# A change to a kernel

A Trainium2 kernel in raw Bass. Each change is traced through the code before it is run; then its result is given, and at the end why.

## The inputs

From the reference program:

~~~python
kernel_name = 'mk_adaln_ffn_d1_seqx_r2_eb3615'
_drawn_inputs = setup_inputs
def setup_inputs(seed: int=0):
    np.random.seed(seed)
    _w = jnp.asarray
    def _rec_inputs():
        import jax
        import jax.numpy as jnp
        _rk = jax.random.key(seed)
        x = -0.0003929 + 0.9999 * jax.random.normal(jax.random.fold_in(_rk, 1), (4, 1024, 512), jnp.float32)
        _lenS = 1024 - jax.random.randint(jax.random.fold_in(_rk, 7), (4,), 0, max(1, 1024 // 4) + 1, jnp.int32)
        _lenS2 = 1024 - jax.random.randint(jax.random.fold_in(_rk, 8), (4,), 0, max(1, 1024 // 4) + 1, jnp.int32)
        itok_B_0_63 = jax.random.randint(jax.random.fold_in(_rk, 11), (4,), 0, 64, jnp.int32)
        return (x, itok_B_0_63)
    x, itok_B_0_63 = _rec_inputs()
    def _L0_cond_setup():
        import jax, jax.numpy as jnp
        import numpy as np
        NUM_CATEGORIES = 64
        INPUT_DIM = 512
        HIDDEN_DIM = 512
        B = 128
        S = 64
        key = jax.random.key(seed)
        kx, kc, kw = jax.random.split(key, 3)
        x = jax.random.normal(kx, (B, S, INPUT_DIM), dtype=jnp.float32)
        cat_ids = jax.random.randint(kc, (B,), 0, NUM_CATEGORIES, dtype=jnp.int32)
        W = 0.02 * jax.random.normal(kw, (NUM_CATEGORIES, INPUT_DIM, HIDDEN_DIM), dtype=jnp.float32)
        b = jnp.zeros((NUM_CATEGORIES, HIDDEN_DIM), dtype=jnp.float32)
        return {'x': x, 'cat_ids': cat_ids, 'W': W, 'b': b}
    _L0_cond_all = _L0_cond_setup()
    _L0_cond_in = {k: v for k, v in _L0_cond_all.items() if k in ('W', 'b')}
    del _L0_cond_all
    def _L0_ffn_setup():
        import math
        import jax, jax.numpy as jnp
        import numpy as np
        B, S, D, F, E = (8, 1024, 512, 2048, 8)
        CAPACITY_FACTOR = 1.0
        key = jax.random.key(seed)
        k1, k2, k3, k4 = jax.random.split(key, 4)
        x = jax.random.normal(k1, (B, S, D), dtype=jnp.float32)
        Wr = jax.random.normal(k2, (D, E), dtype=jnp.float32) * (1.0 / math.sqrt(D))
        W1 = jax.random.normal(k3, (E, D, F), dtype=jnp.float32) * (1.0 / math.sqrt(D))
        W2 = jax.random.normal(k4, (E, F, D), dtype=jnp.float32) * (1.0 / math.sqrt(F))
        return {'x': x, 'Wr': Wr, 'W1': W1, 'W2': W2}
    _L0_ffn_all = _L0_ffn_setup()
    _L0_ffn_in = {k: v for k, v in _L0_ffn_all.items() if k in ('Wr', 'W1', 'W2')}
    del _L0_ffn_all
    return {'x': x, 'itok_B_0_63': itok_B_0_63, 'L0_cond_W': _L0_cond_in['W'], 'L0_cond_b': _L0_cond_in['b'], 'L0_ffn_Wr': _L0_ffn_in['Wr'], 'L0_ffn_W1': _L0_ffn_in['W1'], 'L0_ffn_W2': _L0_ffn_in['W2']}
def setup_inputs(seed=0):
    import zlib
    import numpy as np
    out = dict(_drawn_inputs(seed))
    spreads = {'L0_cond_b': (0.0, 0.1)}
    factors = {}
    for name, (base, spread) in spreads.items():
        noise = np.random.default_rng([zlib.crc32(name.encode()), seed]).standard_normal(out[name].shape)
        drawn = base * np.exp(spread * noise) if base else spread * noise
        out[name] = jnp.asarray(drawn.astype(out[name].dtype))
    for name, factor in factors.items():
        out[name] = (out[name] * factor).astype(out[name].dtype)
    return out
~~~

## The kernel

This version passes the check below. Parts that the changes do not touch are left out, as marked.

~~~python
# ... lines 1 to 7 stand in the diff
    ACTF = mybir.ActivationFunctionType
    AX = mybir.AxisListType
    P = 128
    TOKENS, D = x.shape
    E = w_r.shape[1]
    F = w_1.shape[2]
    CATS = cond_w.shape[0]
    BATCH = cat.shape[1]
    CAP = TOKENS // E
    DK = D // P
    CH = 512
    TPC = CH // P
    NCH = TOKENS // CH
    NT = TOKENS // P
    CPB = NCH // BATCH
    SB = CAP // P
# ... lines 24 to 43 stand in the diff
    NG = CAP // G
    NQ = P // G
    ctx = ExitStack()
    with ctx:
        def sb(name, shape, dt):
            return ctx.enter_context(nc.sbuf_tensor(name, shape, dt))
        def sem(name):
            return ctx.enter_context(nc.semaphore(name))
        stage = sb("stage", [P, 4, DK, CH], f32)
        with nc.sbuf_tensor("x_more", [P, 2, DK, CH], f32) as x_more:
            pass
        w1s = [sb(f"w1_split{n}", [P, 2, DK, CH], f32r) for n in (1, 0)][::-1]
# ... lines 56 to 62 stand in the diff
        logits_t = sb("logits_t", [P, 2, CH], f32)
        ident = sb("ident", [P, P], f32)
        iota_c = sb("iota_c", [P, CAP], f16)
        before = sb("before", [P, P], bf16)
# ... lines 67 to 71 left out
        cat_sb = sb("cat_sb", [1, BATCH], mybir.dt.int32)
# ... lines 73 to 101 left out
        p_all = sb("p_all", [P, E, SB], f32)
        p_cur = sb("p_cur", [P, SB], f32)
        y_ps = ctx.enter_context(nc.psum_tensor("y_ps", [P, SB, D], f32))
# ... lines 105 to 110 stand in the diff
        idx_ps = y_ps[:, 1, 0:NQ * E * SB].rearrange("p (q e s) -> p q e s", q=NQ, e=E)
        m_ps = y_ps[:, 3, 0:DK * E].rearrange("p (m e) -> p m e", m=DK)
        bias_ps = y_ps[:, 3, DK * E:DK * E + 1]
        turn_ps = tp_ps[:, 0, :]
# ... lines 115 to 117 left out
        s_brow = [sem(f"bias_rows{b}_loaded") for b in range(BATCH)]
        s_x0 = [sem(f"first_xt_block{k}") for k in range(DK)]
        s_w0 = [sem(f"first_cond_block{k}") for k in range(DK)]
        s_stage = [sem(f"stage{n}_full") for n in range(4)]
        s_xin = [s_stage[2], s_stage[3], sem("xt_in2_full"), sem("xt_in3_full")]
        s_mask = sem("masks_made")
# ... lines 124 to 128 left out
        s_xhi = sem("xt_hi_done")
        s_xlo = sem("xt_lo_done")
        s_whi = sem("cond_hi_done")
        s_wlo = sem("cond_lo_done")
        s_lt = sem("logits_t_done")
# ... lines 134 to 141 left out
        s_dve = sem("vector_chain")
        s_acc = sem("acc_full")
        s_accf = sem("acc_free")
        s_hlast = sem("last_h_stored")
        s_hst = [sem(f"h_stored{n}") for n in range(2)]
        s_xrow = sem("x_rows_loaded")
        s_drop = sem("dropped_rows_written")
        s_idx = sem("tables_ready")
        s_spread = sem("slots_spread")
        s_quart = sem("quarter_tables_ready")
        s_hq = sem("h_quarters_gathered")
        s_hhi = sem("hidden_hi_done")
# ... lines 154 to 156 left out
        s_w2lo = sem("w2_lo_done")
# ... lines 158 to 163 left out
        s_hg = [sem(f"h_gathered{n}") for n in range(SB)]
        s_rows = sem("h_rows_here")
        s_xg = sem("x_gathered")
        s_put = sem("scattered")
        A_LOADS = [BATCH, BATCH - 1, 1, 2]
        w1_v = w_1.rearrange("e (k p) f -> p e k f", p=P)
        w2_v = w_2.rearrange("e (q k p) d -> p (e q) k d", p=P, k=DK)
        xt_v = x_t.rearrange("(k p) n -> p k n", p=P)
        h_parts = h_rows.rearrange("n (a d) -> (n a) d", a=NQ)
# ... lines 173 to 179 stand in the diff
                sp.dma_start(stage[:, slot, :, :],
                             w1_v[:, bass.ds(e, 1), :, q * CH:(q + 1) * CH].rearrange("p o k f -> p (o k) f")
                             ).then_inc(s_stage[slot], 16)
            def load_w2(n, slot):
                sp.dma_start(stage[:, 2 + slot, :, :],
                             w2_v[:, bass.ds(n, 1), :, :].rearrange("p o k d -> p (o k) d")
# ... lines 186 to 192 stand in the diff
                sp.dma_start(stage[:, 1, k, :], cond_view(0)[:, k, :]).then_inc(s_w0[k], 16)
            def load_cond_wt(b):
                sp.dma_start(stage[:, 0, :, :], cond_wt[bass.ds(cats[b], 1), :, :].rearrange(
# ... lines 196 to 207 stand in the diff
                sp.dma_start(b_col[:, b, :], cond_b[bass.ds(cats[b], 1), :].rearrange("o (p k) -> p (o k)", p=P)
                             ).then_inc(s_const, 16)
            def load_next_xt(c):
                sp.wait_ge(s_xlo, DK + 2 * (c - 4))
                sp.wait_ge(s_lt, c - 3)
                load_xt(c)
            load_xt(2)
            sp.wait_ge(s_wlo, DK)
            sp.dma_start(stage[:, 1, :, :], cond_view(1)).then_inc(s_stage[1], 16)
            load_xt(3)
            sp.wait_ge(s_turn, 1)
            load_cond_wt(1)
            load_bias_rows(1)
            for b in range(2, BATCH):
                load_next_xt(CPB * b)
                load_next_xt(CPB * b + 1)
                sp.wait_ge(s_turn, b)
                load_cond_wt(b)
                sp.wait_ge(s_wlo, DK * b)
                sp.dma_start(stage[:, 1, :, :], cond_view(b)).then_inc(s_stage[1], 16)
                load_bias_rows(b)
            sp.wait_ge(s_xlo, DK + 2 * (NCH - 4))
            sp.wait_ge(s_lt, NCH - 3)
            load_w2(0, 0)
            sp.wait_ge(s_turn, BATCH)
            load_w1(0, 0, 0)
            sp.wait_ge(s_wlo, DK * BATCH)
            load_w1(0, 1, 1)
            sp.wait_ge(s_xlo, DK + 2 * (NCH - 3))
            sp.wait_ge(s_lt, NCH - 2)
            load_w2(1, 1)
            for t in range(TPC):
                sp.wait_ge(s_accf, TPC * (NCH - 1) + t + 1)
                sp.dma_start(h_v[:, NCH - 1, t, :], rows[:, (NCH - 1) % 2, t, :]).then_inc(s_hlast, 16)
            def load_x_rows(e):
                sp.dma_start(b_rows[:, :, :], x_v[:, bass.ds(e, 1), :, :].rearrange("p o t d -> p (o t) d")
                             ).then_inc(s_xrow, 16)
            def load_later(e, q):
                later = q + 2
                sp.wait_ge(s_w1lo, e * (2 * QN) + 2 * (q + 1))
                load_w1(e + later // QN, later % QN, q % 2)
                sp.wait_ge(s_w2lo, e * (2 * QN) + 2 * (q + 1))
                load_w2(e * QN + later, q % 2)
# ... lines 251 to 268 stand in the diff
            nc.gpsimd.memset(zeros[:, :], 0.0).then_inc(s_mask, 1)
            nc.gpsimd.memset(wr32[:, :, :], 0.0).then_inc(s_wr0, 1)
            nc.gpsimd.memset(m32[:, :, :, :], 0.0).then_inc(s_wr0, 1)
            nc.gpsimd.memset(ident[:, :], 0.0).then_inc(s_mask, 1)
            nc.gpsimd.memset(before[:, :], 1.0).then_inc(s_mask, 1)
            nc.gpsimd.memset(payload[:, :, :], 1.0).then_inc(s_mask, 1)
            nc.gpsimd.memset(count[:, 0, :], 0.0).then_inc(s_mask, 1)
            pool.wait_ge(s_mask, 6)
            nc.gpsimd.affine_select(out=ident[:, :], in_=ident[:, :], compare_op=ALU.not_equal, fill=1.0,
                                    base=0, pattern=[[-1, P]], channel_multiplier=1).then_inc(s_mask, 1)
            nc.gpsimd.affine_select(out=before[:, :], in_=before[:, :], compare_op=ALU.is_gt, fill=0.0,
                                    base=0, pattern=[[1, P]], channel_multiplier=-1).then_inc(s_mask, 1)
            nc.gpsimd.iota(iota_c[:, :], pattern=[[1, CAP]], base=0, channel_multiplier=0,
                           allow_small_or_imprecise_dtypes=True).then_inc(s_mask, 1)
            nc.gpsimd.iota(first_e[:, :, :], pattern=[[0, TPB], [-1, E]], base=E, channel_multiplier=0,
                           allow_small_or_imprecise_dtypes=True).then_inc(s_mask, 1)
            nc.gpsimd.iota(payload[:, :, 0], pattern=[[1, NT]], base=0, channel_multiplier=0,
                           allow_small_or_imprecise_dtypes=True).then_inc(s_mask, 1)
            nc.gpsimd.iota(payload[:, :, 1], pattern=[[0, NT]], base=0, channel_multiplier=1,
                           allow_small_or_imprecise_dtypes=True).then_inc(s_mask, 1)
            pool.wait_ge(s_mask, 12)
            nc.gpsimd.tensor_copy(spread_w[:, :, :, :], ident[:, :].rearrange("p (q g) -> p q g", q=NQ)
                                  .unsqueeze(2).to_broadcast([P, NQ, NQ, G])).then_inc(s_mask, 1)
            for c in range(NCH - 1):
                pool.wait_ge(s_accf, TPC * (c + 1))
                pool.dma_start(h_v[:, c, :, :], rows[:, c % 2, :, :]).then_inc(s_hst[c % 2], 16)
            def gather(which, source, e, done):
                for s in range(SB):
                    pool.indirect_dma_start(
                        out=rows[:, which, s, :], out_offset=None, in_=source,
                        in_offset=bass.IndirectOffsetOnAxis(ap=tok_all[:, e, s:s + 1], axis=0),
                        bounds_check=TOKENS - 1, oob_is_err=False).then_inc(done[s], 16)
            def gather_quarters(e):
                for t in range(NG):
                    pool.indirect_dma_start(
                        out=h_quart[:, t * P:(t + 1) * P], out_offset=None, in_=h_parts,
                        in_offset=bass.IndirectOffsetOnAxis(ap=idx_all[:, e, t:t + 1], axis=0),
                        bounds_check=NQ * TOKENS - 1, oob_is_err=False).then_inc(s_hq, 16)
            pool.wait_ge(s_idx, 1)
# ... lines 308 to 318 stand in the diff
                if e + 2 < E:
                    pool.wait_ge(s_tp, DK * (e + 2))
                    gather_quarters(e + 2)
                pool.wait_ge(s_xrow, 16 * (e + 1))
                for t in range(BATCH):
                    pool.indirect_dma_start(
                        out=out, out_offset=bass.IndirectOffsetOnAxis(ap=drop_all[:, BATCH * e + t:BATCH * e + t + 1],
                                                                      axis=0),
                        in_=b_rows[:, t, :], in_offset=None,
                        bounds_check=TOKENS - 1, oob_is_err=False).then_inc(s_drop, 16)
                for s in range(SB):
                    pool.wait_ge(s_y, SB * e + s + 2)
                    pool.indirect_dma_start(
                        out=out, out_offset=bass.IndirectOffsetOnAxis(ap=put_all[:, e, s:s + 1], axis=0),
# ... lines 333 to 339 stand in the diff
        def _(act):
            def split_xt(c, h):
# ... lines 342 to 348 stand in the diff
            def split_first(k):
                act.wait_ge(s_x0[k], 16)
                nc.scalar.activation(xts[:, 0, HI, k, :], stage[:, 2, k, :], ACTF.Copy).then_inc(s_xhi, 1)
            def split_cond(b, k):
                if b == 0:
                    act.wait_ge(s_w0[k], 16)
                else:
                    act.wait_ge(s_stage[1], 16 * b)
                if b >= 2:
                    act.wait_ge(s_acc, TPC * CPB * (b - 1))
                nc.scalar.activation(w2s[:, b % 2, HI, k, :], stage[:, 1, k, :], ACTF.Copy
                                     ).then_inc(s_whi, 1)
            def copy_turned(b):
# ... lines 362 to 364 left out
                nc.scalar.activation(logits_t[:, 1, :], turn_ps, ACTF.Copy).then_inc(s_turnc, 1)
            def copy_logits(c):
                act.wait_ge(s_mcopy, c // CPB + 1)
                act.wait_ge(s_lt, c + 1)
                nc.scalar.activation(logits_t[:, c % 2, :], turn_ps, ACTF.Identity,
                                     bias=bias_g[:, (c // CPB) % 2:(c // CPB) % 2 + 1]).then_inc(s_ltc, 1)
            def exps(b):
                act.wait_ge(s_diff, b + 1)
                nc.scalar.activation(expo[:, :, :], diff[:, :, :], ACTF.Exp).then_inc(s_exp, 1)
            def split_w1(half, stage_count, slot):
                act.wait_ge(s_stage[slot], stage_count)
                ks = slice(2 * half, 2 * half + 2)
                nc.scalar.activation(w1s[slot][:, HI, ks, :], stage[:, slot, ks, :], ACTF.Copy
                                     ).then_inc(s_w1hi, 1)
            def split_w2(half, stage_count, slot):
                act.wait_ge(s_stage[2 + slot], stage_count)
                ks = slice(2 * half, 2 * half + 2)
                nc.scalar.activation(w2s[:, slot, HI, ks, :], stage[:, 2 + slot, ks, :], ACTF.Copy
# ... lines 383 to 394 stand in the diff
                for b in range(1, BATCH):
                    for k in range(DK):
                        if SPLIT_W[b][k] == n:
                            split_cond(b, k)
                if n in M_TURN:
                    copy_turned(M_TURN.index(n))
                if n in ROUTE:
                    copy_logits(ROUTE.index(n))
                if n in CHOOSE:
# ... lines 404 to 412 stand in the diff
            for k in range(DK):
                split_xe(k, 0, k, y_ps[:, k, :])
            with act.Fori(0, E // 2) as pair:
                for par in range(2):
                    for j in range(FT):
# ... lines 418 to 434 stand in the diff
            def then(ins):
                chained[0] += 1
                ins.then_inc(s_dve, 1)
                dve.wait_ge(s_dve, chained[0])
            def split_xt(c, h):
                dve.wait_ge(s_xhi, DK + 2 * (c - 1) + h + 1)
                ks = slice(2 * h, 2 * h + 2)
                nc.vector.tensor_tensor(xts[:, c % 4, LO, ks, :], x_in[c % 4][:, ks, :],
                                        xts[:, c % 4, HI, ks, :].bitcast(f32), ALU.subtract).then_inc(s_xlo, 1)
            def split_first(k):
                dve.wait_ge(s_xhi, k + 1)
                nc.vector.tensor_tensor(xts[:, 0, LO, k, :], stage[:, 2, k, :],
                                        xts[:, 0, HI, k, :].bitcast(f32), ALU.subtract).then_inc(s_xlo, 1)
            def split_cond(b, k):
                dve.wait_ge(s_whi, DK * b + k + 1)
                nc.vector.tensor_tensor(w2s[:, b % 2, LO, k, :], stage[:, 1, k, :],
                                        w2s[:, b % 2, HI, k, :].bitcast(f32), ALU.subtract).then_inc(s_wlo, 1)
            def copy_m(b):
                dve.wait_ge(s_m, b + 1)
                if b >= 2:
                    dve.wait_ge(s_ltc, CPB * (b - 1))
                nc.vector.tensor_copy(m32[:, b % 2, :, 0:E], m_ps)
                nc.vector.tensor_copy(bias_g[:, b % 2:b % 2 + 1], bias_ps).then_inc(s_mcopy, 1)
            def store_h(c, t):
                n = TPC * c + t
                if t == 0 and c >= 2:
                    dve.wait_ge(s_hst[c % 2], 16 * (c // 2))
# ... lines 462 to 470 stand in the diff
            def choose(b):
                dve.wait_ge(s_lg, b + 1)
                then(nc.vector.tensor_reduce(top[:, :], tok_ps, AX.X, ALU.max))
# ... lines 474 to 490 left out
            def place(b):
# ... lines 492 to 509 left out
                for t in range(TPB):
                    last = nc.vector.tensor_scalar(select[:, t, :], iota_c[:, :], place_all[:, TPB * b + t:TPB * b + t + 1], None,
                                                   ALU.is_equal)
                last.then_inc(s_sel, 1)
            def split_w1(half, count, slot):
                dve.wait_ge(s_w1hi, count)
                ks = slice(2 * half, 2 * half + 2)
                nc.vector.tensor_tensor(w1s[slot][:, LO, ks, :], stage[:, slot, ks, :],
                                        w1s[slot][:, HI, ks, :].bitcast(f32), ALU.subtract).then_inc(s_w1lo, 1)
            def split_w2(half, count, slot):
                dve.wait_ge(s_w2hi, count)
                ks = slice(2 * half, 2 * half + 2)
                nc.vector.tensor_tensor(w2s[:, slot, LO, ks, :], stage[:, 2 + slot, ks, :],
                                        w2s[:, slot, HI, ks, :].bitcast(f32), ALU.subtract).then_inc(s_w2lo, 1)
            def make_tables():
                by_e = "p s e -> p e s"
                dve.wait_ge(s_tab, BATCH)
# ... lines 527 to 544 left out
            for a in range(NQ):
                last = nc.vector.memset(part[a * G:(a + 1) * G, :], float(a))
            then(last)
            then(nc.vector.memset(fold[:, :], 0.0))
            dve.wait_ge(s_mask, 13)
# ... lines 550 to 562 stand in the diff
                for b in range(1, BATCH):
                    for k in range(DK):
                        if SPLIT_W[b][k] == n:
                            split_cond(b, k)
                if n in CHOOSE:
                    choose(CHOOSE.index(n))
                if n in PLACE:
                    place(PLACE.index(n))
                if n in M_SUM:
# ... lines 572 to 579 stand in the diff
                dve.wait_ge(s_xehi, n + 1)
                nc.vector.tensor_tensor(xts[:, par, LO, k, :], bank,
                                        xts[:, par, HI, k, :].bitcast(f32), ALU.subtract).then_inc(s_xelo, 1)
            dve.wait_ge(s_spread, 1)
# ... lines 584 to 588 left out
            dve.sem_inc(s_y, 1)
            h_blocks = h_quart.rearrange("p (t j b) -> p b t j", b=DK, j=G)
            def transpose_chunk(k):
                nc.vector.transpose(tp_ps[:, k % 2, :].rearrange("p (t j) -> p t j", j=G), h_blocks[:, k, :, :]
                                    ).then_inc(s_tp, 1)
            with dve.Fori(0, E // 2) as pair:
                for par in range(2):
                    e = pair * 2 + par
                    for j in range(FT):
# ... lines 598 to 618 stand in the diff
                    dve.wait_ge(s_pcur, e + 1)
                    dve.wait_ge(s_xg, e * 64 + 64)
                    for s in range(SB):
                        dve.wait_ge(s_f2, e * SB + s + 1)
                        nc.vector.scalar_tensor_tensor(rows[:, 1, s, :], y_ps[:, s, :], p_cur[:, s:s + 1],
                                                       rows[:, 1, s, :], ALU.mult, ALU.add).then_inc(s_y, 1)
        @block.tensor
        def _(pe):
            PARTS = ((HI, HI), (HI, LO), (LO, HI))
            def m_turn(b):
                pe.wait_ge(s_stage[0], 16 * (b + 1))
                if b == 0:
                    pe.wait_ge(s_const, 16 * (BATCH + 1))
                    pe.wait_ge(s_wr0, 2)
                else:
                    pe.wait_ge(s_ltc, CPB * b)
                    pe.wait_ge(s_mcopy, b)
                for k in range(DK):
                    nc.tensor.matmul(turn_ps[k * G:(k + 1) * G, :], wr32[:, k, :], stage[:, 0, k, :],
                                     start=True, stop=True)
                for k in range(DK):
                    last = nc.tensor.matmul(bias_ps[k * G:(k + 1) * G, :], wr32[:, k, :], b_col[:, b, k:k + 1],
                                            start=True, stop=True)
                last.then_inc(s_turn, 1)
            def m_sum(b):
# ... lines 644 to 646 left out
                for m in range(DK):
                    last = nc.tensor.matmul(m_ps[:, m, :], logits_t[:, 1, m * P:(m + 1) * P], fold[:, :],
                                            start=True, stop=True)
                last.then_inc(s_m, 1)
            def route(c):
                pe.wait_ge(s_mcopy, c // CPB + 1)
# ... lines 653 to 656 left out
                for k in range(DK):
                    last = nc.tensor.matmul(turn_ps[k * G:(k + 1) * G, :], m32[:, (c // CPB) % 2, k, :],
                                            x_in[c % 4][:, k, :], start=True, stop=True)
                last.then_inc(s_lt, 1)
            def by_token(b):
                pe.wait_ge(s_ltc, CPB * (b + 1))
                if b >= 1:
                    pe.wait_ge(s_oh, b)
                for t in range(TPB):
                    last = nc.tensor.matmul(tok_ps[:, t, :], logits_t[:, t // TPC, (t % TPC) * P:(t % TPC + 1) * P],
                                            fold[:, :], start=True, stop=True)
                last.then_inc(s_lg, 1)
# ... lines 669 to 682 left out
            def fill_table(b):
                pe.wait_ge(s_sel, b + 1)
                for t in range(TPB):
                    for s in range(SB):
                        last = nc.tensor.matmul(table_ps[:, s, :], select[:, t, s * P:(s + 1) * P],
                                                packed[:, t, :, :].rearrange("p e q -> p (e q)"),
                                                start=False, stop=(b, t, s) == (BATCH - 1, TPB - 1, SB - 1))
                last.then_inc(s_tab, 1)
# ... lines 691 to 710 stand in the diff
                last.then_inc(s_acc, 1)
            def keep_warm(times):
                for _ in range(times):
# ... lines 714 to 724 stand in the diff
                    m_turn(M_TURN.index(n))
                if n in M_SUM:
                    m_sum(M_SUM.index(n))
                if n in ROUTE:
                    route(ROUTE.index(n))
# ... lines 730 to 741 left out
            for q in range(NQ):
                last = spread(q)
            last.then_inc(s_spread, 1)
            pe.wait_ge(s_accf, NT)
            keep_warm(KEEP_GATHER)
            pe.wait_ge(s_quart, 1)
            for s in range(SB):
                pe.wait_ge(s_hg[s], 16)
                for k in range(DK):
                    last = transpose_block(y_ps[:, k, :], s, k)
                    if s == SB - 1:
                        last.then_inc(s_tp, 1)
                if s < SB - 1:
# ... lines 755 to 775 stand in the diff
                        tile = pair * (2 * FT) + par * FT + j
                        if jj == 0:
                            pe.wait_ge(s_w1lo, pair * (4 * QN) + 2 * (par * QN + j // QF + 1))
                        pe.wait_ge(s_accf, NT - 1 + tile)
                        for k in range(DK):
                            if j == 0:
                                pe.wait_ge(s_xelo, pair * (2 * DK) + par * DK + k + 1)
                            for w, a in PARTS:
                                last = nc.tensor.matmul(acc_ps[:, j % 2, :], w1s[slot][:, w, k, jj * P:(jj + 1) * P],
                                                        xts[:, par, a, k, :],
# ... lines 786 to 798 stand in the diff
    arrays = {
# ... lines 800 to 808 stand in the diff
    }
    nc = bacc.Bacc("TRN2", target_bir_lowering=False, num_devices=1)
    args = [nc.dram_tensor(n, a.shape, mybir.dt.from_np(a.dtype), kind="ExternalInput").ap()
            for n, a in arrays.items()]
    out = nc.dram_tensor("out", x.shape, mybir.dt.float32, kind="ExternalOutput").ap()
    h_rows = nc.dram_tensor("h_rows", x.shape, mybir.dt.float32).ap()
# ... lines 815 to 817 left out
~~~

## The check

Each version is built for the chip and then run in the instruction-level simulator with its race detector on. The run must end, and the outputs must be finite and agree with the reference within bounds. A version can fail by a data race, a semaphore race, a deadlock, NaN or inf, wrong values, a read of memory that it has not written, or a refusal by the build. The simulator fills memory that was never written with NaN and refuses most reads of bytes that still belong to an earlier tile.

## Change 1, to the kernel above

~~~diff
--- before.py
+++ after.py
@@ -1,7 +1,7 @@
 import concourse.bass as bass
 from concourse import mybir
 from contextlib import ExitStack
-def moe_kernel(nc, x, x_t, cat, cond_w, cond_wt, cond_b, w_r, w_1, w_2, out, h_rows):
+def moe_kernel(nc, x, x_t, cat, cond_w, cond_wt, cond_b, cond_br, w_r, w_1, w_2, out, h_rows):
     f32, f32r = mybir.dt.float32, mybir.dt.float32r
     bf16, f16, u32 = mybir.dt.bfloat16, mybir.dt.float16, mybir.dt.uint32
     ALU = mybir.AluOpType
@@ -24,20 +24,21 @@
     FT = F // P
     QF = CH // P
     QN = F // CH
+    HB = 2 * QF
     HI, LO = 0, 1
     TPB = TPC * CPB
     G = 32
-    M_TURN = [1, 6, 11, 17]
-    M_SUM = [2, 7, 12, 18]
-    ROUTE = [3, 4, 8, 9, 13, 15, 19, 21]
-    CHOOSE = [5, 10, 16, 22]
-    PLACE = [6, 11, 18, 24]
-    FILL = [8, 13, 20, 26]
-    SPLIT_X = [None, (1, 2), (4, 5), (6, 7)] + [(TPC * (c - 2), TPC * (c - 2) + 2) for c in range(4, NCH)]
+    M_TURN = [4, 8, 12, 17]
+    M_SUM = [5, 9, 13, 18]
+    ROUTE = [6, 7, 10, 11, 14, 16, 19, 21]
+    CHOOSE = [8, 12, 17, 22]
+    PLACE = [9, 13, 19, 24]
+    FILL = [11, 15, 21, 26]
+    SPLIT_X = [None, None, (4, 5), (6, 7)] + [(TPC * (c - 2), TPC * (c - 2) + 2) for c in range(4, NCH)]
     SPLIT_W = [None, (4, 5, 6, 6)] + [tuple(2 * TPC * (b - 1) + n for n in (1, 3, 3, 5)) for b in range(2, BATCH)]
-    KEEP_FIRST, KEEP_GATHER, KEEP_BLOCK = 22, 20, 2
+    KEEP_FIRST, KEEP_GATHER, KEEP_BLOCK = 14, 20, 2
     SPLIT_W1 = [NT - 8, NT - 5]
-    SPLIT_W2 = [NT - 4, NT - 2]
+    TURN = {2 * QF - 1: (0, 1), 3 * QF - 1: (2, 3)}
     Q = 6
     SKIP = 2 * TOKENS
     G = 32
@@ -56,7 +57,7 @@
         w2s = sb("w2_split", [P, 2, 2, DK, CH], f32r)
         xts = sb("xt_split", [P, 4, 2, DK, CH], f32r)
         x_in = [stage[:, 2, :, :], stage[:, 3, :, :], x_more[:, 0, :, :], x_more[:, 1, :, :]]
-        hts = xts[:, 2, 0, :, :].rearrange("p (r s) c -> p r s c", r=2)
+        hts = xts[:, 2:4, :, :, :].rearrange("p c a (h r) n -> p (c a h) r n", r=2)
         rows = sb("rows", [P, 2, TPC, D], f32)
         b_rows = sb("b_rows", [P, BATCH, D], f32)
         select = sb("select", [P, TPB, CAP], bf16)
@@ -105,6 +106,8 @@
         acc_ps = ctx.enter_context(nc.psum_tensor("acc_ps", [P, 2, CH], f32))
         tp_ps = ctx.enter_context(nc.psum_tensor("tp_ps", [P, 2, CH], f32))
         cond_ps = [acc_ps[:, 0, :], acc_ps[:, 1, :], tp_ps[:, 1, :]]
+        def cond_bank(n):
+            return y_ps[:, 3, :] if n == TPC - 1 else cond_ps[n if n < TPC else (n - TPC) % 3]
         table_ps = y_ps[:, 0, 0:SB * E * Q].rearrange("p (s n) -> p s n", s=SB)
         tok_ps = y_ps[:, 1, 0:TPB * E].rearrange("p (t e) -> p t e", t=TPB)
         rank_ps = y_ps[:, 2, 0:TPB * E]
@@ -173,7 +176,7 @@
         h_quart = rows[:, 0, :, :].rearrange("p t d -> p (t d)")
         x_v = x.rearrange("(e t p) d -> p e t d", p=P, t=BATCH)
         h_v = h_rows.rearrange("(c t p) d -> p c t d", p=P, t=TPC)
-        block = ctx.enter_context(nc.Block())
+        block = ctx.enter_context(nc.Block(no_gpsimd_drain=True))
         @block.sync
         def _(sp):
             def load_w1(e, q, slot):
@@ -186,7 +189,9 @@
                              ).then_inc(s_stage[2 + slot], 16)
             sp.dma_start(cat_sb[0:1, :], cat).then_inc(s_cat, 16)
             sp.wait_ge(s_cat, 16)
-            cats = [sp.value_load(cat_sb[0:1, b:b + 1], min_val=0, max_val=CATS - 1) for b in range(BATCH)]
+            def load_cat(b):
+                return sp.value_load(cat_sb[0:1, b:b + 1], min_val=0, max_val=CATS - 1)
+            cats = [load_cat(0)]
             def cond_view(b):
                 return cond_w[bass.ds(cats[b], 1), :, :].rearrange("o (k p) h -> p (o k) h", p=P)
             for k in range(DK):
@@ -196,12 +201,13 @@
                     "o (p k) d -> p (o k) d", p=P)).then_inc(s_stage[0], 16)
             def load_xt(c):
                 sp.dma_start(x_in[c % 4], xt_v[:, :, c * CH:(c + 1) * CH]).then_inc(s_xin[c % 4], 16)
+            def load_bias_rows(b):
+                sp.dma_start(b_rows[:, b, :], cond_br[bass.ds(cats[b], 1), :].to_broadcast([P, D])
+                             ).then_inc(s_brow[b], 16)
             load_xt(1)
-            def load_bias_rows(b):
-                sp.dma_start(b_rows[:, b, :], cond_b[bass.ds(cats[b], 1), :].to_broadcast([P, D])
-                             ).then_inc(s_brow[b], 16)
             load_bias_rows(0)
             load_cond_wt(0)
+            cats += [load_cat(b) for b in range(1, BATCH)]
             sp.wait_ge(s_wr0, 1)
             sp.dma_start(wr32[:, :, 0:E], w_r.rearrange("(p k) e -> p k e", p=P)).then_inc(s_const, 16)
             for b in range(BATCH):
@@ -251,18 +257,17 @@
             for s in range(SB):
                 sp.wait_ge(s_hg[s], 16)
             with sp.Fori(0, E - 1) as e:
-                sp.wait_ge(s_drop, e * (16 * BATCH))
-                load_x_rows(e)
                 for q in range(QN):
                     load_later(e, q)
-            sp.wait_ge(s_drop, (E - 1) * (16 * BATCH))
-            load_x_rows(E - 1)
+                    if q == 1:
+                        sp.wait_ge(s_drop, e * (16 * BATCH) + 16 * BATCH)
+                        load_x_rows(e)
             for q in range(QN - 2):
                 load_later(E - 1, q)
+            sp.wait_ge(s_drop, E * (16 * BATCH))
+            load_x_rows(E - 1)
             sp.wait_ge(s_w1lo, 2 * (E * QN - 1))
             sp.sem_inc(s_stage[0], 16)
-            sp.wait_ge(s_w2lo, 2 * (E * QN - 1))
-            sp.sem_inc(s_stage[2], 16)
         @block.gpsimd
         def _(pool):
             nc.gpsimd.memset(ones[:, :], 1.0).then_inc(s_mask, 1)
@@ -308,11 +313,12 @@
             pool.wait_ge(s_hst[0], 16 * (NCH // 2))
             pool.wait_ge(s_hst[1], 16 * (NCH // 2 - 1))
             pool.wait_ge(s_hlast, 16 * TPC)
+            pool.sem_inc(s_drop, 16 * BATCH)
             gather(0, h_rows, 0, s_hg)
-            gather(1, x, 0, [s_xg] * SB)
             pool.wait_ge(s_tp, DK)
             pool.wait_ge(s_quart, 1)
             gather_quarters(1)
+            gather(1, x, 0, [s_xg] * SB)
             for e in range(E):
                 pool.wait_ge(s_hq, 16 * NG * min(e + 1, E - 1))
                 pool.sem_inc(s_rows, 1)
@@ -333,7 +339,7 @@
                         in_=rows[:, 1, s, :], in_offset=None,
                         bounds_check=TOKENS - 1, oob_is_err=False).then_inc(s_put, 16)
                 pool.wait_ge(s_put, 16 * SB * (e + 1))
-                pool.wait_ge(s_drop, 16 * BATCH * (e + 1))
+                pool.wait_ge(s_drop, 16 * BATCH * (e + 2))
                 if e + 1 < E:
                     gather(1, x, e + 1, [s_xg] * SB)
         @block.scalar
@@ -342,7 +348,6 @@
                 act.wait_ge(s_xin[c % 4], 16 * (c // 4 + (c % 4 > 0)))
                 if c >= 4:
                     act.wait_ge(s_acc, TPC * (c - 3))
-                    act.wait_ge(s_lt, c - 3)
                 ks = slice(2 * h, 2 * h + 2)
                 nc.scalar.activation(xts[:, c % 4, HI, ks, :], x_in[c % 4][:, ks, :], ACTF.Copy
                                      ).then_inc(s_xhi, 1)
@@ -383,12 +388,15 @@
                                      ).then_inc(s_w2hi, 1)
             for k in range(DK):
                 act.dma_start(stage[:, 2, k, :], xt_v[:, k, 0:CH]).then_inc(s_x0[k], 16)
-            for k in range(DK):
-                split_first(k)
-            for k in range(DK):
-                split_cond(0, k)
+            for k, w in ((0, None), (1, 0), (2, 1), (3, 2), (None, 3)):
+                if k is not None:
+                    split_first(k)
+                if w is not None:
+                    split_cond(0, w)
+            for h in range(2):
+                split_xt(1, h)
             for n in range(NT):
-                for c in range(1, NCH):
+                for c in range(2, NCH):
                     for h in range(2):
                         if SPLIT_X[c][h] == n:
                             split_xt(c, h)
@@ -404,9 +412,6 @@
                     exps(CHOOSE.index(n))
                 if n in SPLIT_W1:
                     split_w1(SPLIT_W1.index(n), 16 * (A_LOADS[0] + 1), 0)
-                if n in SPLIT_W2:
-                    act.wait_ge(s_acc, NT - TPB)
-                    split_w2(SPLIT_W2.index(n), 16 * (A_LOADS[2] + 1), 0)
             def split_xe(n, par, k, bank):
                 act.wait_ge(s_tp, n + 1)
                 nc.scalar.activation(xts[:, par, HI, k, :], bank, ACTF.Copy).then_inc(s_xehi, 1)
@@ -418,17 +423,17 @@
                         q, m = j // QF, j % QF
                         tile = pair * (2 * FT) + par * FT + j
                         act.wait_ge(s_acc, NT + 1 + tile)
-                        nc.scalar.activation(hts[:, j % 2, HI, :], acc_ps[:, j % 2, :], ACTF.Relu
+                        nc.scalar.activation(hts[:, j % HB, HI, :], acc_ps[:, j % 2, :], ACTF.Relu
                                              ).then_inc(s_hhi, 1)
-                        slot = (q + 1) % 2
-                        full = pair * (16 * QN) + 16 * ((par * QN + q + 1) // 2 + 1)
                         if m < 2:
-                            split_w1(m, full + 16 * A_LOADS[slot], slot)
+                            slot = (q + 1) % 2
+                            split_w1(m, pair * (16 * QN) + 16 * ((par * QN + q + 1) // 2 + 1 + A_LOADS[slot]), slot)
                         else:
-                            split_w2(m - 2, full + 16 * A_LOADS[2 + slot], slot)
-                        if FT // 2 - 2 <= j < FT // 2 - 2 + DK:
-                            k = j - (FT // 2 - 2)
-                            split_xe(pair * (2 * DK) + (par + 1) * DK + k, 1 - par, k, tp_ps[:, k % 2, :])
+                            slot = q % 2
+                            split_w2(m - 2, pair * (16 * QN) + 16 * ((par * QN + q) // 2 + 1 + A_LOADS[2 + slot]), slot)
+                        if j in TURN:
+                            for k in TURN[j]:
+                                split_xe(pair * (2 * DK) + (par + 1) * DK + k, 1 - par, k, tp_ps[:, k % 2, :])
         @block.vector
         def _(dve):
             chained = [0]
@@ -462,9 +467,7 @@
                 dve.wait_ge(s_acc, n + 1)
                 if n % (TPC * CPB) == 0:
                     dve.wait_ge(s_brow[c // CPB], 16)
-                nc.vector.tensor_tensor(rows[:, c % 2, t, :].rearrange("p (r b) -> p b r", b=DK),
-                                        cond_ps[n % 3].rearrange("p (b r) -> p b r", b=DK),
-                                        b_rows[:, c // CPB, :].rearrange("p (b r) -> p b r", b=DK),
+                nc.vector.tensor_tensor(rows[:, c % 2, t, :], cond_bank(n), b_rows[:, c // CPB, :],
                                         ALU.add).then_inc(s_accf, 1)
             def wide(v):
                 return v.unsqueeze(2).to_broadcast([P, TPB, E])
@@ -550,13 +553,16 @@
             for g in range(DK):
                 last = nc.vector.tensor_copy(fold[g * G:g * G + E, :], ident[g * G:g * G + E, g * G:g * G + E])
             last.then_inc(s_fold, 1)
-            for k in range(DK):
-                split_first(k)
-            for k in range(DK):
-                split_cond(0, k)
+            for k, w in ((0, None), (1, 0), (2, 1), (3, 2), (None, 3)):
+                if k is not None:
+                    split_first(k)
+                if w is not None:
+                    split_cond(0, w)
+            for h in range(2):
+                split_xt(1, h)
             for n in range(NT):
                 store_h(n // TPC, n % TPC)
-                for c in range(1, NCH):
+                for c in range(2, NCH):
                     for h in range(2):
                         if SPLIT_X[c][h] == n:
                             split_xt(c, h)
@@ -572,8 +578,6 @@
                     copy_m(M_SUM.index(n))
                 if n in SPLIT_W1:
                     split_w1(SPLIT_W1.index(n), SPLIT_W1.index(n) + 1, 0)
-                if n in SPLIT_W2:
-                    split_w2(SPLIT_W2.index(n), SPLIT_W2.index(n) + 1, 0)
                 if n == FILL[-1] + 1:
                     make_tables()
             def split_xe(n, par, k, bank):
@@ -598,21 +602,21 @@
                         q, m = j // QF, j % QF
                         tile = pair * (2 * FT) + par * FT + j
                         dve.wait_ge(s_hhi, tile + 1)
-                        nc.vector.scalar_tensor_tensor(hts[:, j % 2, LO, :], acc_ps[:, j % 2, :], 0.0,
-                                                       hts[:, j % 2, HI, :].bitcast(f32), ALU.max, ALU.subtract
+                        nc.vector.scalar_tensor_tensor(hts[:, j % HB, LO, :], acc_ps[:, j % 2, :], 0.0,
+                                                       hts[:, j % HB, HI, :].bitcast(f32), ALU.max, ALU.subtract
                                                        ).then_inc(s_accf, 1)
-                        slot = (q + 1) % 2
-                        halves = pair * (4 * QN) + 2 * (par * QN + q + 1)
+                        halves = pair * (4 * QN) + 2 * (par * QN + q)
                         if m < 2:
-                            split_w1(m, halves + m + 1, slot)
+                            split_w1(m, halves + m + 3, (q + 1) % 2)
                         else:
-                            split_w2(m - 2, halves + m - 1, slot)
-                        if FT // 2 - 2 <= j < FT // 2 - 2 + DK:
-                            k = j - (FT // 2 - 2)
-                            if k == 0:
+                            split_w2(m - 2, halves + m - 1, q % 2)
+                        if j in TURN:
+                            if TURN[j][0] == 0:
                                 dve.wait_ge(s_rows, pair * 2 + par + 1)
-                            transpose_chunk(k)
-                            split_xe(pair * (2 * DK) + (par + 1) * DK + k, 1 - par, k, tp_ps[:, k % 2, :])
+                            for k in TURN[j]:
+                                transpose_chunk(k)
+                            for k in TURN[j]:
+                                split_xe(pair * (2 * DK) + (par + 1) * DK + k, 1 - par, k, tp_ps[:, k % 2, :])
                     dve.wait_ge(s_y, e * SB + 1)
                     nc.vector.tensor_copy(p_cur[:, :], p_all[:, bass.ds(e, 1), :].rearrange("p o s -> p (o s)")
                                           ).then_inc(s_pcur, 1)
@@ -691,20 +695,35 @@
             def open_table():
                 nc.tensor.matmul(table_ps.rearrange("p s n -> p (s n)"), ones[:, :], zeros[:, 0:SB * E * Q],
                                  start=True, stop=False)
+            def first_tiles():
+                for k in range(DK):
+                    for a, w in PARTS:
+                        if (a, w) == (HI, HI):
+                            pe.wait_ge(s_xhi, k + 1)
+                            pe.wait_ge(s_whi, k + 1)
+                        elif w == LO:
+                            pe.wait_ge(s_wlo, k + 1)
+                        else:
+                            pe.wait_ge(s_xlo, k + 1)
+                        if k == DK - 1:
+                            continue
+                        for t in range(TPC):
+                            nc.tensor.matmul(cond_bank(t), xts[:, 0, a, k, t * P:(t + 1) * P], w2s[:, 0, w, k, :],
+                                             start=(k == 0 and (a, w) == (HI, HI)), stop=False)
+                for t in range(TPC):
+                    for a, w in PARTS:
+                        last = nc.tensor.matmul(cond_bank(t), xts[:, 0, a, DK - 1, t * P:(t + 1) * P],
+                                                w2s[:, 0, w, DK - 1, :], start=False, stop=(a, w) == (LO, HI))
+                    last.then_inc(s_acc, 1)
             def cond_tile(c, t):
                 n = TPC * c + t
-                if n == 0:
-                    pe.wait_ge(s_xlo, DK)
-                elif t == 0:
+                if t == 0:
                     pe.wait_ge(s_xlo, DK + 2 * c)
                     pe.wait_ge(s_wlo, DK * (c // CPB + 1))
-                if n >= 3:
-                    pe.wait_ge(s_accf, n - 2)
+                pe.wait_ge(s_accf, n - 3 if n < TPC + 3 else n - 2)
                 for k in range(DK):
-                    if n == 0:
-                        pe.wait_ge(s_wlo, k + 1)
                     for a, w in PARTS:
-                        last = nc.tensor.matmul(cond_ps[n % 3], xts[:, c % 4, a, k, t * P:(t + 1) * P],
+                        last = nc.tensor.matmul(cond_bank(n), xts[:, c % 4, a, k, t * P:(t + 1) * P],
                                                 w2s[:, (c // CPB) % 2, w, k, :],
                                                 start=(k == 0 and (a, w) == (HI, HI)),
                                                 stop=(k == DK - 1 and (a, w) == (LO, HI)))
@@ -714,11 +733,11 @@
                     nc.tensor.matmul(acc_ps[:, 1, :], ones[:, :], zeros[:, :], start=True, stop=True)
             pe.wait_ge(s_mask, 2)
             keep_warm(KEEP_FIRST)
-            for n in range(NT):
+            first_tiles()
+            pe.wait_ge(s_mask, 13)
+            open_table()
+            for n in range(TPC, NT):
                 cond_tile(n // TPC, n % TPC)
-                if n == 0:
-                    pe.wait_ge(s_mask, 13)
-                    open_table()
                 if n in FILL:
                     fill_table(FILL.index(n))
                 if n in M_TURN:
@@ -755,21 +774,20 @@
                     keep_warm(KEEP_BLOCK)
             with pe.Fori(0, E // 2) as pair:
                 for par in range(2):
-                    def second(j):
-                        slot, kk = (j // QF) % 2, j % QF
-                        tile = pair * (2 * FT) + par * FT + j
-                        if kk == 0:
-                            pe.wait_ge(s_w2lo, pair * (4 * QN) + 2 * (par * QN + j // QF + 1))
-                        if j == 0:
+                    def second(q):
+                        pe.wait_ge(s_w2lo, pair * (4 * QN) + 2 * (par * QN + q + 1))
+                        if q == 0:
                             pe.wait_ge(s_y, pair * (2 * SB) + par * SB + 1)
-                        pe.wait_ge(s_accf, NT + 1 + tile)
+                        pe.wait_ge(s_accf, NT + pair * (2 * FT) + par * FT + QF * (q + 1))
                         for s in range(SB):
-                            for a, w in PARTS:
-                                last = nc.tensor.matmul(y_ps[:, s, :], hts[:, j % 2, a, s * P:(s + 1) * P],
-                                                        w2s[:, slot, w, kk, :],
-                                                        start=(j == 0 and (a, w) == (HI, HI)),
-                                                        stop=(j == FT - 1 and (a, w) == (LO, HI)))
-                            if j == FT - 1:
+                            for jj in range(QF):
+                                j = q * QF + jj
+                                for a, w in PARTS:
+                                    last = nc.tensor.matmul(y_ps[:, s, :], hts[:, j % HB, a, s * P:(s + 1) * P],
+                                                            w2s[:, q % 2, w, jj, :],
+                                                            start=(j == 0 and (a, w) == (HI, HI)),
+                                                            stop=(j == FT - 1 and (a, w) == (LO, HI)))
+                            if q == QN - 1:
                                 last.then_inc(s_f2, 1)
                     for j in range(FT):
                         slot, jj = (j // QF) % 2, j % QF
@@ -786,13 +804,16 @@
                                                         start=(k == 0 and (w, a) == (HI, HI)),
                                                         stop=(k == DK - 1 and (w, a) == (LO, HI)))
                         last.then_inc(s_acc, 1)
-                        if j >= 1:
-                            second(j - 1)
-                    second(FT - 1)
+                        if jj == QF - 1 and j // QF >= 1:
+                            second(j // QF - 1)
+                    second(QN - 1)
 def kernel(**inputs):
     import numpy as np
     import concourse.bacc as bacc
     from concourse.bass_utils import run_bass_kernel_spmd
+    def blocks_last(a):
+        a = np.asarray(a)
+        return np.swapaxes(a.reshape(*a.shape[:-1], -1, 128), -1, -2).reshape(a.shape)
     x = np.ascontiguousarray(inputs["x"])
     batch, seq, width = x.shape
     x = x.reshape(batch * seq, width)
@@ -800,9 +821,10 @@
         "x": x,
         "x_t": np.ascontiguousarray(x.T),
         "cat": np.ascontiguousarray(inputs["itok_B_0_63"]).reshape(1, batch),
-        "cond_w": np.ascontiguousarray(inputs["L0_cond_W"]),
+        "cond_w": np.ascontiguousarray(blocks_last(inputs["L0_cond_W"])),
         "cond_wt": np.ascontiguousarray(np.transpose(inputs["L0_cond_W"], (0, 2, 1))),
         "cond_b": np.ascontiguousarray(inputs["L0_cond_b"]),
+        "cond_br": np.ascontiguousarray(blocks_last(inputs["L0_cond_b"])),
         "w_r": np.ascontiguousarray(inputs["L0_ffn_Wr"]),
         "w_1": np.ascontiguousarray(inputs["L0_ffn_W1"]),
         "w_2": np.ascontiguousarray(inputs["L0_ffn_W2"]),
~~~

### Trace

1. The diff, hunk by hunk.
- Arguments: `cond_br` is added. `HB` is 8. The M_TURN, M_SUM, ROUTE, CHOOSE, PLACE, FILL, SPLIT_X and KEEP_FIRST schedules move. `SPLIT_W2` goes and `TURN` comes.
- `hts` becomes eight slots over `xts[:, 2:4]`. `cond_bank(n)` puts tile 3 in `y_ps[:, 3, :]`. `no_gpsimd_drain=True` is added.
- SP: category loads are split, bias rows come from `cond_br`, x rows load after q == 1, and the `s_stage[2]` increment goes.
- Pool: `s_drop` gains 64 at the start, `gather(1, x, 0)` moves, and the drop wait becomes e+2.
- Scalar and vector: the `s_lt` wait goes, first splits interleave, w2 splits run one quarter later, and turns come in pairs.
- PE: `first_tiles`, new `cond_tile` waits, and `second(q)` by quarter.
- Host: `blocks_last`.

2. Sizes: TOKENS 4096, D 512, E 8, DK 4, TPC 4, NCH 8, NT 32, CPB 2, SB 4, FT 16, QF 4, QN 4, TPB 8.

3. Does the column permutation match? The old store put product column b*128+r at row column r*4+b. `blocks_last` reshapes to [4,128] and swaps, so column r*4+b holds the old b*128+r. The bias uses the same permutation, while `cond_wt` and `b_col` keep the original order. The straight add agrees.

4. `hts` shape: c, a and h are 2 each with r = 2, giving [P,8,2,512]. The merged strides are contiguous. Chunks 6 and 7 used these bytes, but the first Relu waits `s_acc` at 33, behind every conditioning matmul. The Trainium skill's TensorE page has matmuls complete in program order, so those reads are over.

5. Slot reuse: j = 8 rewrites slot 0 after `s_acc` for tile 8, and that matmul follows `second(0)`, which read slots 0 to 3. j = 12 follows `second(1)`. The next expert's j = 0 follows `second(2)` and its j = 4 follows `second(3)`. All are ordered.

6. w2 counts. The vector wait is `halves + m - 1`: for g = 0 it is 1 then 2, and for g = 5 it is 11 then 12. The scalar wait for g = 0 is 16*(0+1+1) = 32, the second load counted on `s_stage[2]`, the one after chunk 4's. For g = 1 it is 48, the third into stage 3. The last, g = 31, needs no load past the end, so the removed `sem_inc(s_stage[2])` has no waiter left. `second(q)` waits for 2*(g+1) halves and for `s_accf` NT+4(g+1), the four tiles it reads. Overwriting `w2s` for g comes after a first matmul that follows `second(g-2)`.

7. `s_drop`: the initial 64 comes after the h stores, hence after the vector reads of `b_rows`. SP waits 64 for e = 0, 128 for e = 1 and 512 for the last load. Expert e's drops cannot start before `s_xrow` 16(e+1), so the counts are exact. No cycle: `s_xrow` for e needs only the halves of q = 0 and 1 and the previous expert's drops.

8. Turns: j = 7 makes k = 0,1 and j = 11 makes k = 2,3. The second pair overwrites `tp_ps` only after `s_xehi` for the first pair. `s_tp` numbers run 4(e+1)+k. The moved x gather still follows all stores from `rows[:, 1]`, and vector waits for it with `s_xg`.

9. Bank rotation: n = 4, 5, 6 reuse acc 0, acc 1, tp 1 with waits 1, 2, 3. n = 7 reuses tile 4's bank with wait 5. n = 31 lands on acc 0, which expert tile 0 writes with a wait of only 31. The earlier `pe.wait_ge(s_accf, NT)` covers that.

10. What of tile 3's bank? `first_tiles` fills `y_ps[:, 3, :]` and increments `s_acc` to 4. Vector reads all 512 columns in `store_h(0, 3)` and raises `s_accf` to 4. The same bank holds `m_ps` (columns 0 to 31) and `bias_ps`, `y_ps[:, 3, DK * E:DK * E + 1]`, column 32. The next PE writer there is `m_turn(0)`, now at n = 4.

11. Run PE by hand: `first_tiles()`, `s_mask` 13, `open_table()` in bank 0, then `cond_tile(1, 0)`. That waits `s_xlo` 6, `s_wlo` 4 and `s_accf` n-3 = 1. At the end of n = 4 comes `m_turn(0)`, whose waits are `s_stage[0]` 16, `s_const` 80 and `s_wr0` 2. These are met by SP loads and two memsets. None requires `s_accf` 4.

12. Could vector's order supply it? The `split_xt(1, h)` calls that satisfy `s_xlo` 6 precede the store loop. Only store 0 is proven by `s_accf` 1; stores 1, 2 and 3 may still be pending. So the four `bias_ps` matmuls write column 32 on all four quadrants with nothing ordering them after the vector read of that column. If vector lags, the output is spoiled; if they overlap, the PSUM page calls a TensorE write beside a VectorE read of one bank and quadrant a collision. Twelve matmuls separate them in likely timing, but the engines are independent and only a semaphore orders them.

13. Does `m_sum(0)` at n = 5 add a wait in time? It comes after the bias write, so it cannot help. In the earlier version `y_ps[:, 3]` held no conditioning tile, so the missing wait is new.

14. CHOOSE and M_TURN now share n = 8, 12 and 17. `copy_turned` overwrites `logits_t[:, 1]`, which `by_token` reads. Its waits are left out, so this stays undecided.

15. x loads: chunk 4 needs `s_lt` 1, from n = 6, and is split at n = 8. Chunk 7 needs `s_lt` 4, from n = 11, and is split from n = 20. No deadlock appears.

16. Weighing: the expert loop and the counts hold. The fault met first is the unordered pair on `y_ps[:, 3, 32]`, the read in `store_h(0, 3)` against the `bias_ps` write in `m_turn(0)`. The values would probably come out right on the usual schedule, so the forecast is a report by the race detector; what remains for a pass is that the detector judges by timing.

Verdict before the run: it fails with a data race (chance of passing: 27 in 100).

### Result

The version failed with a data race.

~~~text
PsumBankConflict: PSUM bank conflict (core 0): PE WRITE(y_ps) and the earlier DVE READ(y_ps) both use PSUM bank 3, partitions 0-31, and nothing orders them: the earlier instruction is DVE instruction #23 and engine PE is only synchronized with DVE instructions through #20.
Prior Instruction I-1495 : DVE TensorTensor wait:S[acc_full]>=4 out=[dt.float32@rows_set+1536:[[4096, 128], [1, 512]]] in=[dt.float32@y_ps_set+1536:[[2048, 128], [1, 512]], dt.float32@b_rows_set:[[2048, 128], [1, 512]]] op=AluOpType.add  update:S[acc_free]++1
Current Instruction I-2288 :  PE Matmult out=[dt.float32@y_ps_set+1568:[[2048, 32], [1, 1]]] in=[dt.float32@b_col_set:[[16, 128], [1, 1]], dt.float32@wr32_set:[[128, 128], [1, 32]]] start_tensor_calc=True stop_tensor_calc=True tile_size=(128, 32) tile_position=(0, 0) 
~~~

## Trying a fix

Steps 10 to 12 found this fault. DVE instruction #23 is the tile 3 read in `store_h(0, 3)`, waiting `acc_full` at 4; I-2288 is the `bias_ps` write in `m_turn(0)` at column 32 (1568 - 1536). PE is synchronized only through #20, store 0. The repair must supply `s_accf` at 4 before that write.

~~~diff
--- before.py
+++ after.py
@@ -635,4 +635,5 @@
                     pe.wait_ge(s_const, 16 * (BATCH + 1))
                     pe.wait_ge(s_wr0, 2)
+                    pe.wait_ge(s_accf, TPC)
                 else:
                     pe.wait_ge(s_ltc, CPB * b)
~~~

Count 4 is raised by `store_h(0, 3)` itself, so all of `m_turn(0)` follows the tile 3 read. No cycle is visible: vector reaches that store after `s_acc` 4 and the bias rows, both independent of `m_turn(0)`. Later writes to bank 3 follow in PE order, and `m_turn(1)` waits for `s_mcopy`. The remaining risk is a hidden second fault, chiefly the shared CHOOSE and M_TURN steps, where the waits of `copy_turned` are left out. Chance of passing: 80 in 100.

The patched version stopped with an error in the simulator.

~~~text
RuntimeError: Attempt to update semaphore #147 dropped_rows_written in software dma but it must start at 0 and instead its value is 64
~~~

### A second try, on top of the first

The first fault no longer shows: the run passed the bank 3 report, so that cause held, and a second fault that it hid appears. Semaphore #147, `dropped_rows_written`, is `s_drop`. The change added `pool.sem_inc(s_drop, 16 * BATCH)`, which leaves it at 64; the first dropped-row scatter is a software DMA that increments it and requires 0. The Trainium skill's DMA page states the same rule: 0 at first DMA use. The seed only shifted every count by 64. For e = 0 it guarded `b_rows`, but SP has already waited for `s_accf` at 28 + 3 + 1 = 32 before its last h store, so every `store_h` read is over. The repair must remove the seed and lower all three waits by 64: SP to 64e and 64(E - 1), pool to 64(e + 1).

~~~diff
--- before.py
+++ after.py
@@ -261,9 +261,9 @@
                     load_later(e, q)
                     if q == 1:
-                        sp.wait_ge(s_drop, e * (16 * BATCH) + 16 * BATCH)
+                        sp.wait_ge(s_drop, e * (16 * BATCH))
                         load_x_rows(e)
             for q in range(QN - 2):
                 load_later(E - 1, q)
-            sp.wait_ge(s_drop, E * (16 * BATCH))
+            sp.wait_ge(s_drop, (E - 1) * (16 * BATCH))
             load_x_rows(E - 1)
             sp.wait_ge(s_w1lo, 2 * (E * QN - 1))
@@ -314,5 +314,4 @@
             pool.wait_ge(s_hst[1], 16 * (NCH // 2 - 1))
             pool.wait_ge(s_hlast, 16 * TPC)
-            pool.sem_inc(s_drop, 16 * BATCH)
             gather(0, h_rows, 0, s_hg)
             pool.wait_ge(s_tp, DK)
@@ -340,5 +339,5 @@
                         bounds_check=TOKENS - 1, oob_is_err=False).then_inc(s_put, 16)
                 pool.wait_ge(s_put, 16 * SB * (e + 1))
-                pool.wait_ge(s_drop, 16 * BATCH * (e + 2))
+                pool.wait_ge(s_drop, 16 * BATCH * (e + 1))
                 if e + 1 < E:
                     gather(1, x, e + 1, [s_xg] * SB)
~~~

`s_drop` now rises only by DMA, from 0 to 512. Each x-row load still waits for all four scatters of the previous expert, and expert e's scatters still follow `s_xrow`, so no uncounted increment can race. The loads keep their new place after q == 1. What remains is a further fault later in the expert loop, such as the eight `hts` slots or the paired turns; both traced as ordered. Chance of passing: 84 in 100.

The patched version passed the check.

The pass confirms both repairs together; the patched version was not run on a chip. The patch cures both faults. The wait for `s_accf` at 4 also holds back the four `turn_ps` matmuls, which do not touch bank 3, so that overlap is given up. Without the seed the `s_drop` counts are those of the earlier version, while the x-row loads keep their place after q == 1. No other printed place needs mending.

## Why change 1 failed

The Trainium skill's PSUM page decides the first fault: engines are to be guarded by bank and quadrant. Before the change no conditioning tile lay in bank 3, so the `bias_ps` write needed no `s_accf` wait. On a chip (not run) an overlap raises `PSUM_COLLISION`, and a colliding read mostly returns wrong data; a late read would see column 32 overwritten.

The second fault falls under the rule that a semaphore raised by software DMAs must be 0 at its first such DMA. Earlier, only the scatters raised `s_drop`.

The trace in hindsight. Steps 10 to 13 decided the first run, naming the very pair that the message prints.

Step 12 is false in "Twelve matmuls separate them": between tile 3's last matmul and the first bias matmul PE issues 17, namely one in `open_table()`, 12 in `cond_tile(1, 0)` and four on `turn_ps`. The forecast did not rest on that count.

The result settles step 16's doubt about timing: the detector reported the missing order. Step 14 rested on left-out lines of `copy_turned`; the patched version keeps that schedule and passed, so the check found no fault there. Step 7's arithmetic on `s_drop` holds, but it tested only order and counts. It did not ask whether a semaphore that DMAs raise may be seeded first, and the run after the first repair was refused for that. So step 16 is false in "the expert loop and the counts hold": with the seed, the first dropped-row scatter of the expert loop finds `s_drop` at 64 and is refused.

To carry over. When a tile is moved into a PSUM bank that other views share, list every access, read or write, that another engine makes to the same bank and quadrants, and check that semaphore waits, direct or through other engines, order it against the tile's own writes and reads. When a count is seeded by hand, check also whether a software DMA (one issued from Pool) raises that semaphore, since it must be 0 at the first such DMA.
